# Fourier-domain channel mixing: 2D DFT, block MLP, soft shrink, inverse DFT

A Trainium2 kernel in raw Bass, and a series of changes to it. Each change is traced through the code, then its result is given.

The kernel walks 16 trips of two pairs; each pair `q` is one batch image and one 96-channel block, held in `xs[p]`. Vector folds mirrored rows. Activation and Vector transpose line groups into the five-slot `ring`, the tensor engine transforms each group into one PSUM bank, and both engines move the results into `ydg`. The tensor engine then mixes channels unit by unit, with Activation rounding and applying ReLU and Vector splitting remainders and shrinking. The inverse pass goes through `ring` again and ends in row transforms, whose halves Vector and Pool add and subtract back into `xs[p]` for the stores. Most handovers between engines are running semaphore counts that grow by a fixed amount per step; a few grow once per trip or are reached once at the start.

## The inputs

The reference program's inputs, by name, type and shape:

~~~text
x: float32 [4, 128, 128, 768]
L0_conv_w1: float32 [2, 8, 96, 96]
L0_conv_b1: float32 [2, 8, 96]
L0_conv_w2: float32 [2, 8, 96, 96]
L0_conv_b2: float32 [2, 8, 96]
~~~

## The kernel

This version passes the check below. Parts that the changes do not touch are left out, as marked.

~~~python
from contextlib import ExitStack
import concourse.bass as bass
from concourse import mybir
ACT = mybir.ActivationFunctionType
ALU = mybir.AluOpType
F32 = mybir.dt.float32
F32R = mybir.dt.float32r
B, H, W, C = 4, 128, 128, 768
NB = 8
CB = C // NB
LAMBD = 0.01
HC = H // 2 + 1
HS = H // 2 - 1
HALF = 64
KW = W // 2 + 1
PAIRS = 2
STEPS = B * NB // PAIRS
BIG = 128
SMALL = 2 * CB - BIG
CUT = BIG - CB
CG = 4
LINE_SIZES = [CG] * 22 + [2] * 4
LINE_GROUPS = [(sum(LINE_SIZES[:i]), n) for i, n in enumerate(LINE_SIZES)]
NG = len(LINE_GROUPS)
assert sum(LINE_SIZES) == CB and NG % 2 == 0
RING = 5
def packer_a(g):
    return "act" if g < RING + 2 or g % 3 == 2 else "dve"
def packer_h(g):
    if g < RING or g in (10, 16, 22):
        return "act"
    return "dve" if g % 2 else "pool"
def mover(g):
    return "dve" if g >= 4 and g % 2 else "act"
def upto(owner, g, who):
    return sum(owner(i) == who for i in range(g + 1))
PACKED_A = {who: upto(packer_a, NG - 1, who) for who in ("act", "dve")}
PACKED_H = {who: upto(packer_h, NG - 1, who) for who in ("act", "dve", "pool")}
MOVED = {who: upto(mover, NG - 1, who) for who in ("act", "dve")}
UNITS = [(g, g + 1) for g in range(0, NG, 2)]
NUNITS = len(UNITS)
UNIT_OF = {g: i for i, unit in enumerate(UNITS) for g in unit}
GROUP_PAIRS = ([[(6, 7), (8, 9), (10, 11), (12, 13)], [(0, 64), (14, 15), (16, 17), (18, 19)]]
               + [[(k + i, k + i + 1) for i in range(0, 8, 2)] for k in range(20, 60, 8)]
               + [[(60, 61), (62, 63)], [(2, 3), (4, 5)], [(1, None)]])
NU = len(GROUP_PAIRS)
EDGES = 1
PARTS = [(u, h) for u in range(NU) for h in range(-(-len(GROUP_PAIRS[u]) // 2))]
NP = len(PARTS)
LATE = 12
FOLD_ROWS = 10
FOLDS = -(-HALF // FOLD_ROWS)
FOLD_IN = {1: (0, 1, 2), 2: (3,), 3: (4,), 4: (5,), 5: (6,)}
HG = 5
NF = HC // HG
PLAIN = 4
HEAD = HG * PLAIN
TAIL = H - HEAD
FIRST_LINES = 20
STORE_AFTER = (1, 3, 5, 7, 9, 11, 12)
LOAD_ROWS = 16
PIECES = HALF // LOAD_ROWS
STORES = 2 * len(STORE_AFTER)
COLS = {}
_at = 0
for _name, _n in (("fwd_w", W), ("fwd_w_odd", W), ("fwd_h", H), ("inv_h", H), ("inv_w_even", W), ("inv_w_odd", W),
                  ("merge_even", H), ("merge_odd", H)):
    COLS[_name] = (_at, _at + _n)
    _at += _n
TABLE = _at
FWD = 2 * W
MIX = {}
# ... lines 73 to 77 left out
MIXED = _at
def transform_table():
    import numpy as np
    def cos(a, b):
        k = np.outer(a, b) % 128
        v = np.cos(2 * np.pi * k / 128)
        v[(k == 32) | (k == 96)] = 0.0
        return v
    def sin(a, b):
        return cos(a, b) * 0 + np.where(np.outer(a, b) % 64 == 0, 0.0, np.sin(2 * np.pi * (np.outer(a, b) % 128) / 128))
# ... lines 88 to 126 left out
    def part(name):
        a, b = MIX[name]
        return out[:, :, a:b]
# ... lines 130 to 144 left out
def build(nc, x, mix, table, out):
    with ExitStack() as ctx:
        def sb(name, shape, dt=F32):
            return ctx.enter_context(nc.sbuf_tensor(name, shape, dt))
        def sem(name):
            return ctx.enter_context(nc.semaphore(name))
        def base():
            return -(-nc.sbuf_base // 32) * 32
        def over(name, shape, dt, at, words):
            return nc.alloc_sbuf_tensor_at(name, shape, dt, offset=at + 4 * words)
# ... lines 155 to 187 left out
        ps = ctx.enter_context(nc.psum_tensor("ps", [128, 8, 512], F32))
# ... lines 189 to 235 left out
        y_plus = sem("y_plus")
        batch_ready = [sem(f"batch_ready{i}") for i in range(len(STORE_AFTER))]
        inv_hi_ready = sem("inv_hi_ready")
        inv_lo_ready = sem("inv_lo_ready")
# ... lines 240 to 244 left out
        line_sems = {"act": line_act, "dve": line_dve}
        def mat(name):
            a, b = COLS[name]
            return tab[:, a:b]
        def w1_parts(t):
            if t is w1lo:
                return tuple(t[:, a:a + BIG] for a in (MIX[n][0] for n in ("w1_small_small", "w1_big", "w1_small_big")))
            return t[:, 0:BIG], t[:, BIG:2 * BIG], t[:, 2 * BIG:3 * BIG]
        def w1_sources():
            a, b = MIX["w1_small_small"][0], MIX["w1_small_big"][0]
            return ((slice(a, a + 2 * BIG), slice(0, 2 * BIG)), (slice(b, b + BIG), slice(2 * BIG, 3 * BIG)))
        def mix_part(name):
            a, b = MIX[name]
            return wts[:, a:b]
        Z_BANK, BIG_BANK, SMALL_BANK, OUT_BANK = 0, 1, 3, 4
        E_BANK = OUT_BANK + 1
        ROW0_BANK = 4
        def line_bank(stage, g):
            return (g + ROW0_BANK + 1) % 8 if stage == 0 else g % 8
        def row_bank(g):
            return 2 * ((g + 1) % 4)
        def lines_before(q, stage, g):
            return 2 * NG * q + stage * NG + g
        def moved_count(q, g, who):
            return MOVED[who] * q + upto(mover, g, who)
        def wait_moved(engine, q, g):
            who = mover(g)
            engine.wait_ge(line_sems[who], moved_count(q, g, who))
        def batch_of(g):
            return next(i for i, last in enumerate(STORE_AFTER) if g <= last)
        def batch_part(g):
            return 2 if g == NF - 1 else 1
        def wait_batch(engine, q, g):
            engine.wait_ge(batch_ready[batch_of(g)], 2 * q + 4)
        def wait_unit(engine, q, g):
            engine.wait_ge(head_moved, NUNITS * q + UNIT_OF[g] + 1)
            engine.wait_ge(lo_moved, NUNITS * q + UNIT_OF[g] + 1)
        def line_moves(g):
            c, n = LINE_GROUPS[g]
            return (ydg[0:127, :, c:c + n],
                    ps[0:127, line_bank(0, g), 0:n * 128].rearrange("p (c k) -> p k c", c=n))
        def unit_parts(i):
            unit = UNITS[i]
# ... lines 288 to 294 left out
            def taken(t):
                t = t[:, :, c:c + m * n]
                return t if n == CG else t.rearrange("p k (b c) -> p k b c", b=m)
            return taken, d[:, 0:HEAD], d[:, HEAD:H]
        def ucopy_of(g):
            a, b = odd_rows(g)
            return ydg[:, a:b, :] if g < PLAIN else ucopy[:, a - HEAD:b - HEAD, :]
        def fold_rows(i):
            return max(FOLD_ROWS * i, 1), min(FOLD_ROWS * i + FOLD_ROWS, HALF)
        def line_pack_moves(p, g):
            c, n = LINE_GROUPS[g]
            return ring[g % RING][:, 0:n, 0:127], xs[p][:, 1:128, c:c + n].rearrange("p h c -> p c h")
        def pack_moves(g, a=0, b=128):
            c, n = LINE_GROUPS[g]
            return ring[g % RING][:, 0:n, a:b], ydg[:, a:b, c:c + n].rearrange("p k c -> p c k")
        def spectrum(kw):
            if kw in (0, KW - 1):
                return yedge, (0 if kw == 0 else 2)
            return ydg, 2 * kw
        def evens(u):
            return [a for a, _ in GROUP_PAIRS[u]]
        def odds(u):
            return [b for _, b in GROUP_PAIRS[u] if b is not None]
        def part_pairs(u, h):
            return GROUP_PAIRS[u][2 * h:2 * h + 2]
        def halves(u):
            return 2 if odds(u) else 1
        def part_at(u, h):
            return PARTS.index((u, h)) + 1
        def last_part(u):
            return part_at(u, (len(GROUP_PAIRS[u]) - 1) // 2)
        def z_bank(u, what):
            if u < 2 and what != 0:
                return OUT_BANK + 2 * u + (what == "small")
            return Z_BANK
        def out_set(u, h):
            return 1 if u == NU - 2 else h
        def out_banks(u, h):
            bank = OUT_BANK + 2 * out_set(u, h)
            return slice(bank, bank + 2)
        def set_before(u, h):
            return max([part_at(*o) for o in PARTS[:part_at(u, h) - 1] if out_set(*o) == out_set(u, h)], default=0)
        def small_rows(u):
            return BIG if odds(u) else SMALL
        def odd_rows(g):
            return max(HG * g, 1), min(HG * g + HG, H // 2)
        def mirror(t, a, b):
            return t[:, H - a:H - b:-1, :]
        with nc.Block() as block:
            @block.sync
            def _(sp):
                sp.dma_start(tab[:, 0:FWD], table[:, 0:FWD]).then_inc(fwd_loaded, 16)
                def load_x(n, b, p):
                    src = x[bass.ds(b, 1), :, :, bass.ds(n * CB, CB)].rearrange("o h w c -> (o w) h c")
                    for i in range(PIECES):
                        a, e = i * LOAD_ROWS, (i + 1) * LOAD_ROWS
                        for lo, hi in ((a, e + (e == HALF)), (H + 1 - e, H + 1 - max(a, 1))):
                            sp.dma_start(xs[p][:, lo:hi, :], src[:, lo:hi, :]).then_inc(x_loaded[p][i], 16)
                def load_weights(n):
                    sp.dma_start(wts[:], mix[bass.ds(n, 1)].rearrange("o p c -> (o p) c")).then_inc(weights_loaded, 16)
# ... lines 355 to 358 left out
                def step(t, last):
                    for p in range(PAIRS):
                        q = t * PAIRS + p
                        if p == PAIRS - 1 and not last:
                            sp.wait_ge(shrunk, NP * q + NP)
                            load_weights((q + 1) // B)
                        b = q % B
                        dst = out[bass.ds(b, 1), :, :, bass.ds(q // B * CB, CB)].rearrange("o h w c -> (o w) h c")
                        a = 0
                        for g in STORE_AFTER:
                            e = HG * (g + 1)
                            wait_batch(sp, q, g)
                            sp.dma_start(dst[:, a:e, :], xs[p][:, a:e, :]).then_inc(stored[p], 16)
                            lo, hi = H - min(e, H // 2) + 1, H - max(a, 1) + 1
                            sp.dma_start(dst[:, lo:hi, :], xs[p][:, lo:hi, :]).then_inc(stored[p], 16)
                            a = e
                        sp.wait_ge(stored[p], (t + 1) * 16 * STORES)
                        if not last:
                            load_x((q + PAIRS) // B, (q + PAIRS) % B, p)
                with sp.Fori(0, STEPS - 1) as t:
                    step(t, False)
                step(STEPS - 1, True)
            @block.tensor
            def _(pe):
                def forward_lines(q, p):
                    pe.wait_ge(uv_ready, NF * q + NF - 3)
                    wait_batch(pe, q - 1, PLAIN - 1)
                    pe.wait_ge(pairs_folded, FOLDS * (q + 1))
                    pe.matmul(ps[:, ROW0_BANK, 0:CB], mat("fwd_w"), xs[p][:, 0, :],
                              start=True, stop=True).then_inc(row0_done, 1)
                    for g in range(NG):
                        bank = line_bank(0, g)
                        if g == 7:
                            pe.wait_ge(row0_copied, q + 1)
                        elif g > 7:
                            wait_moved(pe, q, g - 8)
                        elif g % 2:
                            pe.wait_ge(uv_ready, NF * q + NF - 3 + (g + 1) // 2)
                        who = packer_a(g)
                        pe.wait_ge(line_pack_sems[who], PACKED_A[who] * q + upto(packer_a, g, who))
                        for j in range(LINE_GROUPS[g][1]):
                            o = ps[:, bank, j * 128:(j + 1) * 128]
                            slot = ring[g % RING][:, j, :]
                            pe.matmul(o[0:HALF], slot[:, 0:HALF], mat("fwd_w"), start=True, stop=True)
                            mm = pe.matmul(o[HALF:127], slot[:, HALF:127], mat("fwd_w_odd"), start=True, stop=True)
                        mm.then_inc(line_done, 1)
                def inverse_lines(q):
                    for g in range(NG):
                        if g >= 8:
                            wait_unit(pe, q, g - 8)
                        who = packer_h(g)
                        pe.wait_ge(pack_sems[who], PACKED_H[who] * q + upto(packer_h, g, who))
                        if g < RING:
                            pe.wait_ge(tail_packed, RING * q + g + 1)
                        for j in range(LINE_GROUPS[g][1]):
                            mm = pe.matmul(ps[:, line_bank(1, g), j * 128:(j + 1) * 128], ring[g % RING][:, j, :],
                                           mat("inv_h"), start=True, stop=True)
                        mm.then_inc(line_done, 1)
                def lines_moved(q):
                    for who in ("act", "dve"):
                        pe.wait_ge(line_sems[who], moved_count(q, NG - 1, who))
                def fwd_big(q, u, h):
                    if u == EDGES and h == 0:
                        pe.wait_ge(edges_copied, q + 1)
                    if h == 0 and u in (1, 2):
                        pe.wait_ge(zbig_ready, NP * q + part_at(u - 1, 0))
                    elif h == 0 and u > 2:
                        pe.wait_ge(zsmall_ready, NU * q + u)
                    elif u > 1:
                        pe.wait_ge(zbig_ready, NP * q + part_at(u, 0))
                    pairs = part_pairs(u, h)
# ... lines 430 to 471 left out
                def mix1_columns(q, u):
                    n = len(evens(u)) * H
                    for i in range(halves(u)):
                        mm = pe.matmul(ps[i * SMALL:(i + 1) * SMALL, SMALL_BANK, 0:n],
                                       mix_part("w1_big")[:, BIG:2 * CB], zbig[u % 2][:, i * n:(i + 1) * n],
                                       start=False, stop=True)
                    mm.then_inc(small_mixed, 1)
                def mix1_rows(q, u):
                    n = len(evens(u)) * H
                    hi, lo = w1_parts(w1hi)[2], w1_parts(w1lo)[2]
                    zh, zl = zsmall_hi[u % 2], zsmall_lo[u % 2]
                    for w, z, stop in ((lo, zh, False), (hi, zh, False), (hi, zl, True)):
                        for i in range(halves(u)):
                            half = slice(i * SMALL, (i + 1) * SMALL)
                            mm = pe.matmul(ps[:, BIG_BANK + i, 0:n], w[half], z[half, 0:n], start=False, stop=stop)
                    mm.then_inc(big_mixed, 1)
                def mix2_outputs(u, h):
                    for k in range(len(part_pairs(u, h))):
                        for i in range(halves(u)):
                            yield (ps[:, out_banks(u, h).start + i, k * 2 * CB:(k + 1) * 2 * CB], 2 * h + k, i, k == 0)
                def mix2_whole(q, u):
                    pe.wait_ge(hbig_ready, NU * q + u + 1)
                    n = len(evens(u))
                    for h in range(-(-n // 2)):
                        if set_before(u, h):
                            pe.wait_ge(bias_done, NP * q + set_before(u, h))
                        for o, pair, i, first in mix2_outputs(u, h):
                            k = i * n + pair
                            mm = pe.matmul(o, hbig[:, k * H:(k + 1) * H], mix_part("w2_big"),
                                           start=first, stop=False, skip_group_check=True)
                    mm.then_inc(hbig_read, 1)
                def mix2_rows(q, u):
                    pe.wait_ge(hsmall_ready, NU * q + u + 1)
                    for h in range(-(-len(evens(u)) // 2)):
                        for o, pair, i, _ in mix2_outputs(u, h):
                            half = slice(i * SMALL, (i + 1) * SMALL)
                            mm = pe.matmul(o, hsmall[half, pair * H:(pair + 1) * H], mix_part("w2_small")[half],
                                           start=False, stop=True, skip_group_check=True)
                        mm.then_inc(mix2_done, 1)
                def merge(q):
                    pe.wait_ge(shrunk, NP * q + part_at(EDGES, 0))
                    pe.wait_ge(bias_done, NP * q + part_at(NU - 3, 0))
                    o = ps[:, E_BANK, 0:2 * CB].rearrange("p (k c) -> p k c", k=2)
                    pe.matmul(o, mat("merge_even"), edge[:, :, 0:CB], start=True, stop=False)
                    pe.matmul(o, mat("merge_odd"), edge[:, :, CB:2 * CB], start=False, stop=True).then_inc(merge_done, 1)
                def keep_warm(q, n):
                    pe.wait_ge(zsmall_ready, NU * q + NU)
                    for i in range(n):
                        pe.matmul(ps[:, Z_BANK, 0:H], mat("inv_h"), mat("fwd_h"), start=True, stop=True)
                def split_rows(o, hi, lo, a, b, cols):
                    yh, yl = yhi[:, a:b, cols], ylo[:, a - HEAD:b - HEAD, cols]
                    pe.matmul(o, lo, yh, start=True, stop=False)
                    pe.matmul(o, hi, yh, start=False, stop=False)
                    return pe.matmul(o, hi, yl, start=False, stop=True)
                def odd_part(q, g, cols):
                    a, b = odd_rows(g)
                    o = ps[:, row_bank(g) + 1, 0:(b - a) * CB].rearrange("p (h c) -> p h c", c=CB)[:, :, cols]
                    return split_rows(o, odd_hi[:], odd_lo[:], HC + a - 1, HC + b - 1, cols)
                def even_part(q, g, cols):
                    o = ps[:, row_bank(g), 0:HG * CB].rearrange("p (h c) -> p h c", c=CB)[:, :, cols]
                    a, b = HG * g, HG * g + HG
                    if g < PLAIN:
                        return pe.matmul(o, mat("inv_w_even"), ydg[:, a:b, cols], start=True, stop=True)
                    return split_rows(o, even_hi[:], even_lo[:], a, b, cols)
                def rows(q, g):
                    if g >= 4:
                        pe.wait_ge(uv_ready, NF * q + NF + g - 3)
                    odd_part(q, g, slice(0, CB)).then_inc(v_done, 1)
                    even_part(q, g, slice(0, CB)).then_inc(u_done, 1)
                def first_rows(q):
                    c = LINE_GROUPS[FIRST_LINES][0]
                    wait_unit(pe, q, FIRST_LINES - 1)
                    pe.wait_ge(inv_lo_ready, 1)
                    odd_part(q, 0, slice(0, c))
                    even_part(q, 0, slice(0, c))
                    wait_unit(pe, q, NG - 1)
                    odd_part(q, 0, slice(c, CB)).then_inc(v_done, 1)
                    even_part(q, 0, slice(c, CB)).then_inc(u_done, 1)
                pe.wait_ge(fwd_loaded, 16)
                pe.wait_ge(cleared, 1)
                with pe.Fori(0, STEPS) as t:
                    for p in range(PAIRS):
                        q = t * PAIRS + p
                        forward_lines(q, p)
                        pe.wait_ge(table_loaded, 16)
                        lines_moved(q)
                        pe.wait_ge(row0_moved, 32 * (q + 1))
                        for it in range(NU):
                            fwd_big(q, it, 0)
                            if it == 1 and p == 0:
                                pe.wait_ge(signs_set, t + 1)
                                pe.wait_ge(w1lo_ready, t + 1)
                            if it == 1:
                                fwd_big(q, it, 1)
                            if it >= 1:
                                mix1_whole(q, it - 1)
                            if it != 1 and (it, 1) in PARTS:
                                fwd_big(q, it, 1)
                            if it >= 2:
# ... lines 571 to 576 left out
                                mix2_rows(q, it - 2)
                        mix2_whole(q, NU - 2)
                        mix2_rows(q, NU - 2)
                        mix1_whole(q, NU - 1)
                        mix1_columns(q, NU - 1)
                        mix1_rows(q, NU - 1)
                        merge(q)
                        mix2_whole(q, NU - 1)
                        mix2_rows(q, NU - 1)
                        keep_warm(q, 5)
                        inverse_lines(q)
                        first_rows(q)
                        for g in range(1, NF):
                            rows(q, g)
            @block.scalar
            def _(act):
                def pack_lines(q, p, g):
                    if g >= RING:
                        act.wait_ge(line_done, lines_before(q, 0, g - RING) + 1)
                    act.copy(*line_pack_moves(p, g)).then_inc(line_packed_act, 1)
                def pack(q, g):
                    act.wait_ge(line_done, lines_before(q, 1, g - RING) + 1)
                    act.copy(*pack_moves(g)).then_inc(packed_act, 1)
                def lines(q, p):
                    for g in range(NG):
                        if mover(g) == "act":
                            act.wait_ge(line_done, lines_before(q, 0, g) + 1)
                            act.copy(*line_moves(g)).then_inc(line_act, 1)
                        n = g + RING
                        if n < NG and packer_a(n) == "act":
                            pack_lines(q, p, n)
                def inverse_lines(q):
                    for g in range(NG):
                        n = g + RING
                        if n < NG and packer_h(n) == "act":
                            pack(q, n)
                        if g == UNITS[UNIT_OF[g]][-1]:
                            taken, head, tail = unit_parts(UNIT_OF[g])
                            act.wait_ge(line_done, lines_before(q, 1, g) + 1)
                            act.copy(taken(ydg[:, 0:HEAD, :]), head).then_inc(head_moved, 1)
                            act.copy(taken(yhi[:, HEAD:H, :]), tail).then_inc(hi_moved, 1)
                def move_row0(q):
                    act.wait_ge(row0_done, q + 1)
                    act.copy(row0[:], ps[:, ROW0_BANK, 0:CB]).then_inc(row0_copied, 1)
                    act.wait_ge(row0_copied, q + 1)
                    act.dma_start(ydg[127:128, :, :], row0[:]).then_inc(row0_moved, 16)
                    act.dma_start(yedge[127:128, 0:4:2, :],
                                  row0[0:2]).then_inc(row0_moved, 16)
                def early_pack(q, g):
                    act.wait_ge(shrunk, NP * q + last_part(NU - 3))
                    act.copy(*pack_moves(g, LATE, 128)).then_inc(packed_act, 1)
                def copy_big(q, u, h):
                    act.wait_ge(zbig_done, NP * q + part_at(u, h))
                    if u == 0 and h == 0:
                        act.wait_ge(y_plus, NF * q + NF)
                        wait_batch(act, q - 1, NF - 1)
                    if u >= 2:
                        act.wait_ge(big_mixed, NU * q + u - 1)
                    k, n, m = len(part_pairs(u, h)) * H, len(evens(u)) * H, halves(u)
                    dst = zbig[u % 2][:, 0:m * n].rearrange("p (i n) -> p i n", i=m)[:, :, 2 * h * H:2 * h * H + k]
                    act.copy(dst, ps[:, z_bank(u, h), 0:m * k].rearrange("p (i n) -> p i n", i=m)).then_inc(zbig_ready, 1)
                def round_big(q, u):
                    act.wait_ge(zbig_ready, NP * q + last_part(u))
                    if u:
                        act.wait_ge(split_read, NU * q + u)
                    n = halves(u) * len(evens(u)) * H
                    act.copy(zhi[:, 0:n], zbig[u % 2][:, 0:n]).then_inc(zhi_ready, 1)
                def round_small(q, u):
                    act.wait_ge(zsmall_done, NU * q + u + 1)
                    if u >= 2:
                        act.wait_ge(big_mixed, NU * q + u - 1)
                    n, r = len(GROUP_PAIRS[u]) * H, small_rows(u)
                    act.copy(zsmall_hi[u % 2][0:r, 0:n],
                             ps[0:r, z_bank(u, "small"), 0:n]).then_inc(zsmall_hi_ready, 1)
                def relu(q, u):
                    n, r, m = len(evens(u)) * H, small_rows(u), halves(u)
# ... lines 653 to 656 left out
                    act.activation(hbig[:, 0:m * n].rearrange("p (i n) -> p i n", i=m),
                                   ps[:, BIG_BANK:BIG_BANK + m, 0:n], ACT.Relu, bias=b1[:, 0:1]).then_inc(hbig_ready, 1)
                    act.wait_ge(small_mixed, NU * q + u + 1)
                    if u:
                        act.wait_ge(mix2_done, NP * q + last_part(u - 1))
                    act.activation(hsmall[0:r, 0:n], ps[0:r, SMALL_BANK, 0:n], ACT.Relu,
                                   bias=b1[0:r, 1:2]).then_inc(hsmall_ready, 1)
                def step(t, last):
                    for p in range(PAIRS):
                        q = t * PAIRS + p
                        move_row0(q)
                        lines(q, p)
                        if p == 0:
                            act.wait_ge(weights_loaded, (t + 1) * 16)
                            a, b = MIX["w1_big"][0], MIX["w2_big"][1]
                            w = wts[CB:BIG, a:b].rearrange("p (i c) -> p i c", i=2)[:, :, 0:CB]
                            act.mul(w, w, -1.0)
                            a = MIX["w1_small_big"][0]
                            w = wts[:, a:a + 2 * BIG].rearrange("p (i c) -> p i c", i=2)[:, :, 0:CB]
                            act.mul(w, w, -1.0).then_inc(signs_set, 1)
                            act.wait_ge(signs_set, t + 1)
                            for w, to in w1_sources():
                                mm = act.copy(w1hi[:, to], wts[:, w])
                            mm.then_inc(w1hi_ready, 1)
                        for it in range(NU + 1):
                            if it < NU:
                                for h in range(2):
                                    if (it, h) in PARTS:
                                        copy_big(q, it, h)
                                round_big(q, it)
                                round_small(q, it)
                            if it == NU:
                                early_pack(q, 0)
                            if it >= 1:
                                relu(q, it - 1)
                        early_pack(q, 1)
                        act.wait_ge(merge_done, q + 1)
                        act.copy(ydg[:, 0:2, :].rearrange("p k c -> p (k c)"),
                                 ps[:, E_BANK, 0:2 * CB]).then_inc(merged, 1)
                        for g in range(2, RING):
                            early_pack(q, g)
                        act.wait_ge(merged, q + 1)
                        act.wait_ge(shrunk, NP * q + NP)
                        inverse_lines(q)
                        if not (last and p == PAIRS - 1):
                            act.wait_ge(pairs_folded, FOLDS * (q + 2))
                            act.wait_ge(line_done, lines_before(q + 1, 0, 0))
                            for g in range(RING):
                                pack_lines(q + 1, 1 - p, g)
                act.wait_ge(cleared, 1)
                act.wait_ge(pairs_folded, FOLDS)
                for g in range(RING):
                    pack_lines(0, 0, g)
                act.wait_ge(table_loaded, 16)
                act.copy(odd_hi[:], mat("inv_w_odd"))
                act.copy(even_hi[:], mat("inv_w_even")).then_inc(inv_hi_ready, 1)
                with act.Fori(0, STEPS - 1) as t:
                    step(t, False)
                step(STEPS - 1, True)
            @block.vector
            def _(dve):
                def fold(q, p, i):
                    a, b = fold_rows(i)
                    xp, xm = xs[p][:, a:b, :], mirror(xs[p], a, b)
                    if i == FOLDS - 1:
                        edges = xs[p][:, 0:HALF + 1:HALF, :]
                        dve.tensor_tensor(edges, edges, edges, ALU.add)
                    dve.tensor_tensor(xp, xp, xm, ALU.add).then_inc(pair_sums, 1)
                    dve.wait_ge(pair_sums, FOLDS * q + i + 1)
                    dve.scalar_tensor_tensor(xm, xm, -2.0, xp, ALU.mult, ALU.add).then_inc(pairs_folded, 1)
                def pack_lines(q, p, g):
                    dve.wait_ge(line_done, lines_before(q, 0, g - RING) + 1)
                    dve.tensor_copy(*line_pack_moves(p, g)).then_inc(line_packed_dve, 1)
                def pack(q, g):
                    dve.wait_ge(line_done, lines_before(q, 1, g - RING) + 1)
                    dve.tensor_copy(*pack_moves(g)).then_inc(packed_dve, 1)
                def lines(q, p):
                    for g in range(NG):
                        if mover(g) == "dve":
                            dve.wait_ge(line_done, lines_before(q, 0, g) + 1)
                            dve.tensor_copy(*line_moves(g)).then_inc(line_dve, 1)
                        n = g + RING
                        if n < NG and packer_a(n) == "dve":
                            pack_lines(q, p, n)
                def inverse_lines(q):
                    for g in range(NG):
                        n = g + RING
                        if n < NG and packer_h(n) == "dve":
                            pack(q, n)
                        if g == UNITS[UNIT_OF[g]][-1]:
                            taken, _, tail = unit_parts(UNIT_OF[g])
                            dve.wait_ge(hi_moved, NUNITS * q + UNIT_OF[g] + 1)
                            dve.tensor_tensor(taken(ylo), tail, taken(yhi[:, HEAD:H, :]),
                                              ALU.subtract).then_inc(lo_moved, 1)
                def copy_edges(q):
                    for who in ("act", "dve"):
                        dve.wait_ge(line_sems[who], moved_count(q, NG - 1, who))
                    dve.tensor_copy(yedge[0:HALF, 0:4:2, :], ydg[0:HALF, 0:2, :])
                    dve.tensor_copy(yedge[HALF:127, 1:4:2, :], ydg[HALF:127, 0:2, :]).then_inc(edges_copied, 1)
                def split_weights(t):
                    dve.wait_ge(w1hi_ready, t + 1)
                    for w, to in w1_sources():
                        mm = dve.tensor_tensor(w1lo[:, w], wts[:, w], w1hi[:, to], ALU.subtract)
                    mm.then_inc(w1lo_ready, 1)
                def remainder(q, u):
                    dve.wait_ge(zhi_ready, NU * q + u + 1)
                    n = halves(u) * len(evens(u)) * H
                    dve.tensor_tensor(zlo[:, 0:n], zbig[u % 2][:, 0:n], zhi[:, 0:n], ALU.subtract).then_inc(zlo_ready, 1)
                    n, r = len(GROUP_PAIRS[u]) * H, small_rows(u)
                    dve.wait_ge(zsmall_hi_ready, NU * q + u + 1)
                    dve.tensor_tensor(zsmall_lo[u % 2][0:r, 0:n], ps[0:r, z_bank(u, "small"), 0:n],
                                      zsmall_hi[u % 2][0:r, 0:n], ALU.subtract).then_inc(zsmall_ready, 1)
                def shrink(q, u, h):
                    pairs, m = part_pairs(u, h), halves(u)
                    ne, at = len(pairs), part_at(u, h)
                    n = m * ne * 2 * CB
                    v, c = biased[at % 2][:, 0:n], clamped[:, 0:n]
                    def parts(t):
                        return t.rearrange("p (i k c) -> p i k c", i=m, c=2 * CB)
                    d = ps[:, out_banks(u, h), 0:ne * 2 * CB][:, 0:m].rearrange("p i (k c) -> p i k c", c=2 * CB)
                    b2 = mix_part("b2").rearrange("p (i k c) -> p i k c", i=1, k=1).broadcast_to([128, m, ne, 2 * CB])
                    dve.wait_ge(mix2_done, NP * q + at)
                    if at > 1:
                        dve.wait_ge(shrunk, NP * q + at - 1)
                    else:
                        wait_batch(dve, q - 1, NF - 1)
                    dve.tensor_tensor(parts(v), d, b2, ALU.add).then_inc(bias_done, 1)
                    dve.wait_ge(bias_done, NP * q + at)
                    dve.tensor_scalar(c, v, LAMBD, -LAMBD, ALU.min, ALU.max).then_inc(clamp_done, 1)
                    dve.wait_ge(clamp_done, NP * q + at)
                    first = 0
                    if (u, h) == (EDGES, 0):
                        dve.tensor_tensor(edge[:], parts(v)[:, :, 0, :], parts(c)[:, :, 0, :], ALU.subtract)
                        first = 1
                    lo = 2 * pairs[first][0]
                    dst = ydg[:, lo:lo + 2 * m * (ne - first), :].rearrange("p (k i r) c -> p i k (r c)", i=m, r=2)
                    dve.tensor_tensor(dst, parts(v)[:, :, first:ne, :], parts(c)[:, :, first:ne, :],
                                      ALU.subtract).then_inc(shrunk, 1)
                def add_halves(q, p, g):
                    a, b = odd_rows(g)
                    xm = mirror(xs[p], a, b)
                    u, v = (ps[:, row_bank(g) + i, 0:HG * CB].rearrange("p (h c) -> p h c", c=CB) for i in (0, 1))
                    dve.wait_ge(v_done, NF * q + g + 1)
                    dve.scalar_tensor_tensor(xm, xm, 0.5, v[:, 0:b - a, :], ALU.mult, ALU.add)
                    dve.wait_ge(u_done, NF * q + g + 1)
                    lo = a - HG * g
                    for h in (0, HALF):
                        if HG * g <= h < HG * g + HG:
                            dve.scalar_tensor_tensor(xs[p][:, h, :], xs[p][:, h, :], 0.5, u[:, h - HG * g, :],
                                                     ALU.mult, ALU.add)
                    dve.scalar_tensor_tensor(ucopy_of(g), xs[p][:, a:b, :], 0.5, u[:, lo:lo + b - a, :],
                                             ALU.mult, ALU.add).then_inc(uv_ready, 1)
                def wait_loaded(p, times, i):
                    a, b = fold_rows(i)
                    for piece in range(a // LOAD_ROWS, (b - 1) // LOAD_ROWS + 1):
                        dve.wait_ge(x_loaded[p][piece], times * 32)
                def fold_in(q, t, p, it):
                    for i in FOLD_IN[it]:
                        wait_loaded(1 - p, t + 1 + p, i)
                        fold(q + 1, 1 - p, i)
                def to_mixing(q, t, p):
                    lines(q, p)
                    copy_edges(q)
                    if p == 0:
                        split_weights(t)
                    remainder(q, 0)
                    remainder(q, 1)
                def step(t, last):
                    for p in range(PAIRS):
                        q = t * PAIRS + p
                        fold_next = not (last and p == PAIRS - 1)
                        if fold_next:
                            fold_in(q, t, p, 1)
                        for it in range(2, NU + 2):
                            if it < NU:
                                remainder(q, it)
                            for h in range(2):
                                if (it - 2, h) in PARTS:
                                    shrink(q, it - 2, h)
                            if it in FOLD_IN and fold_next:
                                fold_in(q, t, p, it)
                        dve.wait_ge(merged, q + 1)
                        dve.wait_ge(shrunk, NP * q + NP)
                        for g in range(RING):
                            dve.tensor_copy(*pack_moves(g, 0, LATE)).then_inc(tail_packed, 1)
                        inverse_lines(q)
                        for g in range(NF):
                            add_halves(q, p, g)
                        if fold_next:
                            to_mixing(q + 1, t + p, 1 - p)
                dve.memset(yedge[:], 0.0).then_inc(cleared, 1)
                dve.memset(clamped[0:1, 0:1], 0.0).then_inc(uv_ready, NF)
                dve.memset(clamped[0:1, 1:2], 0.0).then_inc(y_plus, NF)
                for i, ready in enumerate(batch_ready):
                    dve.memset(clamped[0:1, 2 + i:3 + i], 0.0).then_inc(ready, 2)
                dve.wait_ge(uv_ready, NF)
                dve.wait_ge(y_plus, NF)
                for ready in batch_ready:
                    dve.wait_ge(ready, 2)
# ... lines 856 to 861 left out
                dve.tensor_tensor(odd_lo[:], mat("inv_w_odd"), odd_hi[:], ALU.subtract)
                dve.tensor_tensor(even_lo[:], mat("inv_w_even"), even_hi[:], ALU.subtract).then_inc(inv_lo_ready, 1)
                with dve.Fori(0, STEPS - 1) as t:
                    step(t, False)
                step(STEPS - 1, True)
            @block.gpsimd
            def _(pool):
                def pack(q, g):
                    pool.wait_ge(line_seen, PACKED_H["pool"] * q + upto(packer_h, g, "pool"))
                    pool.wait_ge(line_done, lines_before(q, 1, g - RING) + 1)
                    pool.tensor_tensor(turn[:], turn[:], turn[:], ALU.mult).then_inc(line_seen, 1)
                    pool.tensor_copy(*pack_moves(g)).then_inc(packed_pool, 1)
                def add(q, p, g):
                    a, b = odd_rows(g)
                    pool.wait_ge(uv_ready, NF * q + NF + g + 1)
                    pool.tensor_tensor(xs[p][:, a:b, :], ucopy_of(g), mirror(xs[p], a, b), ALU.add).then_inc(y_plus, 1)
                def subtract(q, p, g):
                    a, b = odd_rows(g)
                    xm = mirror(xs[p], a, b)
                    pool.wait_ge(y_plus, NF * q + NF + g + 1)
                    pool.tensor_tensor(xm, ucopy_of(g), xm, ALU.subtract).then_inc(batch_ready[batch_of(g)], batch_part(g))
                def step(t):
                    for p in range(PAIRS):
                        q = t * PAIRS + p
                        for g in range(RING, NG):
                            if packer_h(g) == "pool":
                                pack(q, g)
                        for g in range(NF):
                            add(q, p, g)
                            subtract(q, p, g)
# ... lines 892 to 895 left out
def kernel(x, L0_conv_w1, L0_conv_b1, L0_conv_w2, L0_conv_b2):
# ... lines 897 to 903 left out
    args = [nc.dram_tensor(f"in_{name}", a.shape, mybir.dt.from_np(a.dtype), kind="ExternalInput").ap()
            for name, a in arrays.items()]
    out = nc.dram_tensor("out", (B, H, W, C), F32, kind="ExternalOutput").ap()
# ... lines 907 to 910 left out
~~~

## The check

Each version is built for the chip and then run in the instruction-level simulator with its race detector on. The run must end, and the outputs must be finite and agree with the reference within bounds. A version can fail by a data race (a PSUM bank conflict among them), a semaphore race, a deadlock, NaN or inf, wrong values, a read of memory that it has not written, or a refusal by the build. The simulator fills memory that was never written with NaN and refuses most reads of bytes that still belong to an earlier tile.

## Change 1, to the kernel above

~~~diff
--- before.py
+++ after.py
@@ -25,13 +25,17 @@
 assert sum(LINE_SIZES) == CB and NG % 2 == 0
 RING = 5
 def packer_a(g):
-    return "act" if g < RING + 2 or g % 3 == 2 else "dve"
+    if g < 18:
+        return "act" if g < RING + 2 or g % 3 else "dve"
+    return "act" if g % 3 == 2 else "dve"
 def packer_h(g):
     if g < RING or g in (10, 16, 22):
         return "act"
     return "dve" if g % 2 else "pool"
 def mover(g):
-    return "dve" if g >= 4 and g % 2 else "act"
+    if g < 14:
+        return "act" if g < 4 or g % 3 == 2 else "dve"
+    return "dve" if g % 2 else "act"
 def upto(owner, g, who):
     return sum(owner(i) == who for i in range(g + 1))
 PACKED_A = {who: upto(packer_a, NG - 1, who) for who in ("act", "dve")}
@@ -779,7 +783,7 @@
                     if at > 1:
                         dve.wait_ge(shrunk, NP * q + at - 1)
                     else:
-                        wait_batch(dve, q - 1, NF - 1)
+                        dve.wait_ge(y_plus, NF * q + NF)
                     dve.tensor_tensor(parts(v), d, b2, ALU.add).then_inc(bias_done, 1)
                     dve.wait_ge(bias_done, NP * q + at)
                     dve.tensor_scalar(c, v, LAMBD, -LAMBD, ALU.min, ALU.max).then_inc(clamp_done, 1)
@@ -806,6 +810,11 @@
                                                      ALU.mult, ALU.add)
                     dve.scalar_tensor_tensor(ucopy_of(g), xs[p][:, a:b, :], 0.5, u[:, lo:lo + b - a, :],
                                              ALU.mult, ALU.add).then_inc(uv_ready, 1)
+                def subtract(q, p, g):
+                    a, b = odd_rows(g)
+                    xm = mirror(xs[p], a, b)
+                    dve.wait_ge(y_plus, NF * q + NF + g + 1)
+                    dve.tensor_tensor(xm, ucopy_of(g), xm, ALU.subtract).then_inc(batch_ready[batch_of(g)], batch_part(g))
                 def wait_loaded(p, times, i):
                     a, b = fold_rows(i)
                     for piece in range(a // LOAD_ROWS, (b - 1) // LOAD_ROWS + 1):
~~~

The change reassigns `packer_a` and `mover` groups between Activation and Vector, makes the first `shrink` wait on `y_plus` instead of the last batch, and defines an uncalled Vector `subtract`. Two things are to be checked: whether the owners' counts still guard every `ring` slot and PSUM bank, and whether Pool's last `subtract` has finished with `ucopy` before `shrink` writes any bytes they share.

In `lines`, iteration `g` on either engine waits only for `line_done` at 52q+g+1, for its move of group g and for its pack of group g+5. That count means the tensor engine has read slot `g % 5`, which group g+5 reuses. The tensor engine's thresholds come from `upto` on the same functions, now 17 and 9 packs and 13 and 13 moves. Each owner works in ascending g, so a prefix count names the right group. Group g above 7 takes the bank of g-8 behind `wait_moved(pe, q, g - 8)`. Slots and banks stay guarded.

Pool's last `subtract` of step q-1 adds 2 to `batch_ready[6]`; `y_plus` counts adds only. But `copy_big(q, 0, 0)` on Activation executes `wait_batch(act, q - 1, NF - 1)`, 2q+2. `relu(q, 0)` follows it there and raises `hsmall_ready`, which `mix2_rows(q, 0)` awaits before raising `mix2_done`. The first `shrink` awaits `mix2_done` at 17q+1 before any write, so that `subtract` is already over.

Verdict: it passes the check.

Result: the version passed the check.

## Change 2, to the kernel above

~~~diff
--- before.py
+++ after.py
@@ -50,7 +50,7 @@
 LATE = 12
 FOLD_ROWS = 10
 FOLDS = -(-HALF // FOLD_ROWS)
-FOLD_IN = {1: (0, 1, 2), 2: (3,), 3: (4,), 4: (5,), 5: (6,)}
+FOLD_IN = {1: (0, 1), 2: (2,), 3: (3,), 4: (4,), 5: (5,), 6: (6,)}
 HG = 5
 NF = HC // HG
 PLAIN = 4
@@ -258,9 +258,10 @@
             return wts[:, a:b]
         Z_BANK, BIG_BANK, SMALL_BANK, OUT_BANK = 0, 1, 3, 4
         E_BANK = OUT_BANK + 1
-        ROW0_BANK = 4
+        ROW0_BANK = 2
+        FIRST_BANK = 5
         def line_bank(stage, g):
-            return (g + ROW0_BANK + 1) % 8 if stage == 0 else g % 8
+            return (g + FIRST_BANK) % 8 if stage == 0 else g % 8
         def row_bank(g):
             return 2 * ((g + 1) % 4)
         def lines_before(q, stage, g):
@@ -383,16 +384,11 @@
                 def forward_lines(q, p):
                     pe.wait_ge(uv_ready, NF * q + NF - 3)
                     wait_batch(pe, q - 1, PLAIN - 1)
-                    pe.wait_ge(pairs_folded, FOLDS * (q + 1))
-                    pe.matmul(ps[:, ROW0_BANK, 0:CB], mat("fwd_w"), xs[p][:, 0, :],
-                              start=True, stop=True).then_inc(row0_done, 1)
                     for g in range(NG):
                         bank = line_bank(0, g)
-                        if g == 7:
-                            pe.wait_ge(row0_copied, q + 1)
-                        elif g > 7:
+                        if g > 7:
                             wait_moved(pe, q, g - 8)
-                        elif g % 2:
+                        elif g % 2 and g < 7:
                             pe.wait_ge(uv_ready, NF * q + NF - 3 + (g + 1) // 2)
                         who = packer_a(g)
                         pe.wait_ge(line_pack_sems[who], PACKED_A[who] * q + upto(packer_a, g, who))
@@ -402,8 +398,14 @@
                             pe.matmul(o[0:HALF], slot[:, 0:HALF], mat("fwd_w"), start=True, stop=True)
                             mm = pe.matmul(o[HALF:127], slot[:, HALF:127], mat("fwd_w_odd"), start=True, stop=True)
                         mm.then_inc(line_done, 1)
+                def transform_row0(q, p):
+                    pe.wait_ge(pairs_folded, FOLDS * (q + 1))
+                    pe.matmul(ps[:, ROW0_BANK, 0:CB], mat("fwd_w"), xs[p][:, 0, :],
+                              start=True, stop=True).then_inc(row0_done, 1)
                 def inverse_lines(q):
                     for g in range(NG):
+                        if g == ROW0_BANK:
+                            pe.wait_ge(row0_copied, q + 2)
                         if g >= 8:
                             wait_unit(pe, q, g - 8)
                         who = packer_h(g)
@@ -583,7 +585,8 @@
                         merge(q)
                         mix2_whole(q, NU - 1)
                         mix2_rows(q, NU - 1)
-                        keep_warm(q, 5)
+                        keep_warm(q, 4)
+                        transform_row0(q + 1, 1 - p)
                         inverse_lines(q)
                         first_rows(q)
                         for g in range(1, NF):
@@ -615,9 +618,10 @@
                             act.wait_ge(line_done, lines_before(q, 1, g) + 1)
                             act.copy(taken(ydg[:, 0:HEAD, :]), head).then_inc(head_moved, 1)
                             act.copy(taken(yhi[:, HEAD:H, :]), tail).then_inc(hi_moved, 1)
-                def move_row0(q):
+                def copy_row0(q):
                     act.wait_ge(row0_done, q + 1)
                     act.copy(row0[:], ps[:, ROW0_BANK, 0:CB]).then_inc(row0_copied, 1)
+                def move_row0(q):
                     act.wait_ge(row0_copied, q + 1)
                     act.dma_start(ydg[127:128, :, :], row0[:]).then_inc(row0_moved, 16)
                     act.dma_start(yedge[127:128, 0:4:2, :],
@@ -664,7 +668,6 @@
                 def step(t, last):
                     for p in range(PAIRS):
                         q = t * PAIRS + p
-                        move_row0(q)
                         lines(q, p)
                         if p == 0:
                             act.wait_ge(weights_loaded, (t + 1) * 16)
@@ -693,6 +696,8 @@
                         act.wait_ge(merge_done, q + 1)
                         act.copy(ydg[:, 0:2, :].rearrange("p k c -> p (k c)"),
                                  ps[:, E_BANK, 0:2 * CB]).then_inc(merged, 1)
+                        act.wait_ge(row0_moved, 32 * (q + 1))
+                        copy_row0(q + 1)
                         for g in range(2, RING):
                             early_pack(q, g)
                         act.wait_ge(merged, q + 1)
@@ -703,10 +708,16 @@
                             act.wait_ge(line_done, lines_before(q + 1, 0, 0))
                             for g in range(RING):
                                 pack_lines(q + 1, 1 - p, g)
+                            act.wait_ge(v_done, NF * q + NF)
+                            act.wait_ge(u_done, NF * q + NF)
+                            wait_batch(act, q, PLAIN - 1)
+                            move_row0(q + 1)
                 act.wait_ge(cleared, 1)
                 act.wait_ge(pairs_folded, FOLDS)
                 for g in range(RING):
                     pack_lines(0, 0, g)
+                copy_row0(0)
+                move_row0(0)
                 act.wait_ge(table_loaded, 16)
                 act.copy(odd_hi[:], mat("inv_w_odd"))
                 act.copy(even_hi[:], mat("inv_w_even")).then_inc(inv_hi_ready, 1)
@@ -827,6 +838,8 @@
                         fold_next = not (last and p == PAIRS - 1)
                         if fold_next:
                             fold_in(q, t, p, 1)
+                        else:
+                            dve.memset(clamped[0:1, 0:1], 0.0).then_inc(pairs_folded, FOLDS)
                         for it in range(2, NU + 2):
                             if it < NU:
                                 remainder(q, it)
~~~

The change moves the row-zero transform to the end of the preceding step's mixing, in bank 2, splits `copy_row0` from `move_row0`, and spreads `FOLD_IN` over one more iteration. Two things are to be checked: whether each `row0_done` count that `copy_row0` awaits is reached by a matmul not depending on that copy, and whether bank 2 is free from `transform_row0` until `copy_row0` ends.

`row0_done` gains one from each `transform_row0`, and the tensor engine's call is `transform_row0(q + 1, 1 - p)`, behind all the mixing of step q. Activation, ahead of its loop, packs groups 0 to 4 and enters `copy_row0(0)`, which waits for `row0_done` at 1. The tensor engine begins step 0 with that count at 0. In `forward_lines` it passes groups 0 to 4 on five counts of `line_packed_act`. Group 5 has `packer_a(5)` equal to "act", so it needs a sixth. That pack belongs to `lines(0, 0)`, which Activation issues behind `copy_row0(0)`. Activation waits for a row-zero matmul, and the tensor engine cannot reach its first one without Activation's sixth pack. `line_done` stops at 5 and the circle is closed.

For bank 2, `mix2_whole(q, NU - 1)` awaits `hbig_ready` at 10q+10, after the `relu` reads of banks 1 and 2, and `inverse_lines` awaits `row0_copied` at q+2 before group 2. That place is ordered, but step 0 never gets there.

Verdict: it deadlocks.

Result: the version deadlocked.

~~~text
DeadlockException: Deadlock detected!
simulate(): machine quiescent with 52 timeline(s) still parked — deadlock:
  core 0 I-2986: parked on SemWait { wait: SyncWait { sync_type: semaphore, id: 115, ant_name: Some("row0_done"), wait_mode: sem_ge_imm, wait_value: Some(1), wait_reg: None }, receive_overhead_ns: 8 }
  core 0 I-2988: parked on DeviceAcquire { device: Engine { engine: Activation, component: WAIT_STAGE }, role: OTHER, parts: DeviceParts { mask: 65535, mode: 0 } }
  core 0 I-4482: parked on SemWait { wait: SyncWait { sync_type: semaphore, id: 122, ant_name: Some("line_done"), wait_mode: sem_ge_imm, wait_value: Some(6), wait_reg: None }, receive_overhead_ns: 7 }
  core 0 I-4484: parked on DeviceAcquire { device: Engine { engine: DVE, component: WAIT_STAGE }, role: OTHER, parts: DeviceParts { mask: 65535, mode: 0 } }
[cut]
~~~

## Change 3, on top of change 1

~~~diff
--- before.py
+++ after.py
@@ -783,7 +783,7 @@
                     if at > 1:
                         dve.wait_ge(shrunk, NP * q + at - 1)
                     else:
-                        dve.wait_ge(y_plus, NF * q + NF)
+                        wait_batch(dve, q - 1, NF - 1)
                     dve.tensor_tensor(parts(v), d, b2, ALU.add).then_inc(bias_done, 1)
                     dve.wait_ge(bias_done, NP * q + at)
                     dve.tensor_scalar(c, v, LAMBD, -LAMBD, ALU.min, ALU.max).then_inc(clamp_done, 1)
@@ -810,11 +810,6 @@
                                                      ALU.mult, ALU.add)
                     dve.scalar_tensor_tensor(ucopy_of(g), xs[p][:, a:b, :], 0.5, u[:, lo:lo + b - a, :],
                                              ALU.mult, ALU.add).then_inc(uv_ready, 1)
-                def subtract(q, p, g):
-                    a, b = odd_rows(g)
-                    xm = mirror(xs[p], a, b)
-                    dve.wait_ge(y_plus, NF * q + NF + g + 1)
-                    dve.tensor_tensor(xm, ucopy_of(g), xm, ALU.subtract).then_inc(batch_ready[batch_of(g)], batch_part(g))
                 def wait_loaded(p, times, i):
                     a, b = fold_rows(i)
                     for piece in range(a // LOAD_ROWS, (b - 1) // LOAD_ROWS + 1):
~~~

The change restores the first `shrink`'s wait on the previous step's last batch and removes the uncalled Vector `subtract`, keeping the reassigned `packer_a` and `mover` groups. Two things are to be checked: whether that wait orders Pool's last reads of `ucopy` before `shrink` writes any bytes they share, and whether the new owners' counts guard every `ring` slot and PSUM bank without a circular wait.

Batch 6 holds only group 12, and `batch_part(12)` is 2. With the seed of 2, `wait_batch(dve, q - 1, NF - 1)` asks for 2q+2, the value left by step q-1's last `subtract`. The Trainium skill's "GPSIMD Engine Reference" says a Pool core starts an instruction once it has finished its share of the one before, so completion of group 12 on all cores covers the earlier reads of `ucopy`. The wait stands ahead of the first write in `shrink`. Pool's chain reaches back through `y_plus` and `uv_ready` to `add_halves(q - 1, 1 - p, 12)`, which Vector issues before `to_mixing`, so Vector does not wait on itself.

Group 9 is Vector's first pack, made in iteration 4 of `lines` after `line_done` reaches 52q+5; the tensor engine awaits `line_packed_dve` at 9q+1. Group 12 reuses bank 1 of group 4, whose mover is Vector, and awaits `line_dve` at 13q+1. In general group g needs a pack from iteration g-5 and a move from iteration g-8, and those wait only for groups up to g-5. Indices always fall, so no circle forms.

Verdict: it passes the check.

Result: the version passed the check.

## Change 4, to the kernel above

~~~diff
--- before.py
+++ after.py
@@ -50,7 +50,7 @@
 LATE = 12
 FOLD_ROWS = 10
 FOLDS = -(-HALF // FOLD_ROWS)
-FOLD_IN = {1: (0, 1, 2), 2: (3,), 3: (4,), 4: (5,), 5: (6,)}
+FOLD_IN = {1: (0, 1), 2: (2,), 3: (3,), 4: (4,), 5: (5,), 6: (6,)}
 HG = 5
 NF = HC // HG
 PLAIN = 4
@@ -258,9 +258,10 @@
             return wts[:, a:b]
         Z_BANK, BIG_BANK, SMALL_BANK, OUT_BANK = 0, 1, 3, 4
         E_BANK = OUT_BANK + 1
-        ROW0_BANK = 4
+        ROW0_BANK = 2
+        FIRST_BANK = 5
         def line_bank(stage, g):
-            return (g + ROW0_BANK + 1) % 8 if stage == 0 else g % 8
+            return (g + FIRST_BANK) % 8 if stage == 0 else g % 8
         def row_bank(g):
             return 2 * ((g + 1) % 4)
         def lines_before(q, stage, g):
@@ -383,16 +384,11 @@
                 def forward_lines(q, p):
                     pe.wait_ge(uv_ready, NF * q + NF - 3)
                     wait_batch(pe, q - 1, PLAIN - 1)
-                    pe.wait_ge(pairs_folded, FOLDS * (q + 1))
-                    pe.matmul(ps[:, ROW0_BANK, 0:CB], mat("fwd_w"), xs[p][:, 0, :],
-                              start=True, stop=True).then_inc(row0_done, 1)
                     for g in range(NG):
                         bank = line_bank(0, g)
-                        if g == 7:
-                            pe.wait_ge(row0_copied, q + 1)
-                        elif g > 7:
+                        if g > 7:
                             wait_moved(pe, q, g - 8)
-                        elif g % 2:
+                        elif g % 2 and g < 7:
                             pe.wait_ge(uv_ready, NF * q + NF - 3 + (g + 1) // 2)
                         who = packer_a(g)
                         pe.wait_ge(line_pack_sems[who], PACKED_A[who] * q + upto(packer_a, g, who))
@@ -402,8 +398,14 @@
                             pe.matmul(o[0:HALF], slot[:, 0:HALF], mat("fwd_w"), start=True, stop=True)
                             mm = pe.matmul(o[HALF:127], slot[:, HALF:127], mat("fwd_w_odd"), start=True, stop=True)
                         mm.then_inc(line_done, 1)
+                def transform_row0(q, p):
+                    pe.wait_ge(pairs_folded, FOLDS * (q + 1))
+                    pe.matmul(ps[:, ROW0_BANK, 0:CB], mat("fwd_w"), xs[p][:, 0, :],
+                              start=True, stop=True).then_inc(row0_done, 1)
                 def inverse_lines(q):
                     for g in range(NG):
+                        if g == ROW0_BANK:
+                            pe.wait_ge(row0_copied, q + 2)
                         if g >= 8:
                             wait_unit(pe, q, g - 8)
                         who = packer_h(g)
@@ -549,6 +551,7 @@
                     even_part(q, 0, slice(c, CB)).then_inc(u_done, 1)
                 pe.wait_ge(fwd_loaded, 16)
                 pe.wait_ge(cleared, 1)
+                transform_row0(0, 0)
                 with pe.Fori(0, STEPS) as t:
                     for p in range(PAIRS):
                         q = t * PAIRS + p
@@ -583,7 +586,8 @@
                         merge(q)
                         mix2_whole(q, NU - 1)
                         mix2_rows(q, NU - 1)
-                        keep_warm(q, 5)
+                        keep_warm(q, 4)
+                        transform_row0(q + 1, 1 - p)
                         inverse_lines(q)
                         first_rows(q)
                         for g in range(1, NF):
@@ -615,9 +619,10 @@
                             act.wait_ge(line_done, lines_before(q, 1, g) + 1)
                             act.copy(taken(ydg[:, 0:HEAD, :]), head).then_inc(head_moved, 1)
                             act.copy(taken(yhi[:, HEAD:H, :]), tail).then_inc(hi_moved, 1)
-                def move_row0(q):
+                def copy_row0(q):
                     act.wait_ge(row0_done, q + 1)
                     act.copy(row0[:], ps[:, ROW0_BANK, 0:CB]).then_inc(row0_copied, 1)
+                def move_row0(q):
                     act.wait_ge(row0_copied, q + 1)
                     act.dma_start(ydg[127:128, :, :], row0[:]).then_inc(row0_moved, 16)
                     act.dma_start(yedge[127:128, 0:4:2, :],
@@ -664,7 +669,6 @@
                 def step(t, last):
                     for p in range(PAIRS):
                         q = t * PAIRS + p
-                        move_row0(q)
                         lines(q, p)
                         if p == 0:
                             act.wait_ge(weights_loaded, (t + 1) * 16)
@@ -693,6 +697,8 @@
                         act.wait_ge(merge_done, q + 1)
                         act.copy(ydg[:, 0:2, :].rearrange("p k c -> p (k c)"),
                                  ps[:, E_BANK, 0:2 * CB]).then_inc(merged, 1)
+                        act.wait_ge(row0_moved, 32 * (q + 1))
+                        copy_row0(q + 1)
                         for g in range(2, RING):
                             early_pack(q, g)
                         act.wait_ge(merged, q + 1)
@@ -703,10 +709,16 @@
                             act.wait_ge(line_done, lines_before(q + 1, 0, 0))
                             for g in range(RING):
                                 pack_lines(q + 1, 1 - p, g)
+                            act.wait_ge(v_done, NF * q + NF)
+                            act.wait_ge(u_done, NF * q + NF)
+                            wait_batch(act, q, PLAIN - 1)
+                            move_row0(q + 1)
                 act.wait_ge(cleared, 1)
                 act.wait_ge(pairs_folded, FOLDS)
                 for g in range(RING):
                     pack_lines(0, 0, g)
+                copy_row0(0)
+                move_row0(0)
                 act.wait_ge(table_loaded, 16)
                 act.copy(odd_hi[:], mat("inv_w_odd"))
                 act.copy(even_hi[:], mat("inv_w_even")).then_inc(inv_hi_ready, 1)
@@ -827,6 +839,8 @@
                         fold_next = not (last and p == PAIRS - 1)
                         if fold_next:
                             fold_in(q, t, p, 1)
+                        else:
+                            dve.memset(clamped[0:1, 0:1], 0.0).then_inc(pairs_folded, FOLDS)
                         for it in range(2, NU + 2):
                             if it < NU:
                                 remainder(q, it)
~~~

The change computes row zero one step ahead in bank 2, with one `transform_row0(0, 0)` before the loop, splits `copy_row0` from `move_row0`, and respreads `FOLD_IN`. Two things are to be checked: whether all readers of partition 127 of `ydg` and `yedge` have finished before `move_row0` overwrites it, and whether bank 2 is free from `transform_row0` until `copy_row0` ends.

`move_row0(q + 1)` follows waits for `v_done` and `u_done` at 13q+13 and for `batch_ready[1]` at 2q+4. The first two counts come with `rows(q, 12)`. The Trainium skill's "TensorE: Matmul & The Clock Gate" has matmuls complete in program order, so the mixing matmuls and `even_part` have read `ydg` and `yedge`. `first_rows` had awaited every unit, hence every inverse pack out of `ydg`. Pool reads `ydg` through `ucopy_of(g)` for groups 0 to 3, and batch 1 closes with the `subtract` of group 3. Partition 127 has no reader left.

Before `transform_row0(q + 1, 1 - p)`, `mix2_whole(q, NU - 1)` awaits `hbig_ready` at 10q+10, so `relu` has left bank 2. `keep_warm` uses bank 0; line groups 0 and 1 use banks 0 and 1; group 2 awaits `row0_copied` at q+2, the count of `copy_row0(q + 1)`. For the call before the loop, forward group 5 takes bank 2. Its pack is Activation's sixth, behind `move_row0(0)`, which awaits `row0_copied` at 1. Bank 2 is exclusive throughout.

Verdict: it passes the check.

Result: the version passed the check.

## Change 5, on top of change 4

~~~diff
--- before.py
+++ after.py
@@ -586,8 +586,7 @@
                         merge(q)
                         mix2_whole(q, NU - 1)
                         mix2_rows(q, NU - 1)
-                        keep_warm(q, 4)
-                        transform_row0(q + 1, 1 - p)
+                        keep_warm(q, 5)
                         inverse_lines(q)
                         first_rows(q)
                         for g in range(1, NF):
~~~

The change replaces `keep_warm(q, 4)` and the in-loop `transform_row0(q + 1, 1 - p)` with `keep_warm(q, 5)`, keeping the `transform_row0` before the loop. Two things are to be checked: whether the fifth `keep_warm` matmul writes `Z_BANK` only while no other engine uses it, and whether `row0_done` reaches the count that `copy_row0(q + 1)` awaits in every step.

`keep_warm` opens with `pe.wait_ge(zsmall_ready, NU * q + NU)`. That count comes from `remainder(q, 9)`, Vector's read of `z_bank(9, "small")`, which is bank 0, and it had itself awaited `round_small(q, 9)` on Activation. Bank 0 is next written by group 0 of `inverse_lines`, on the same tensor engine. A fifth matmul there is as well ordered as the fourth.

`row0_done` gains one from each `transform_row0`. The call before `pe.Fori` brings it to 1, which satisfies `copy_row0(0)`; the call inside the loop is gone. In step 0 Activation makes `early_pack` of groups 0 and 1, copies the merged edge, and enters `copy_row0(1)`, which awaits `row0_done` at 2. The tensor engine runs inverse groups 0 and 1, taking `line_done` to 28. At `g == ROW0_BANK` it awaits `row0_copied` at 2, while `copy_row0(0)` has left it at 1. The missing count belongs to `copy_row0(1)`, parked on a matmul that the tensor engine's loop does not issue. Both engines stop inside step 0.

Verdict: it deadlocks.

Result: the version deadlocked.

~~~text
DeadlockException: Deadlock detected!
simulate(): machine quiescent with 12 timeline(s) still parked — deadlock:
  The program has branches, so an instruction said to be still to come may never run.
  Core 0: ACT is stuck at I-3334 (TensorCopy, kernel.py:623): row0_done (Sem115) is 1 and must be >= 2. Everything found on this core that adds to it has run; PE I-446 (Matmult, kernel.py:403) is the last in program order.
  Core 0: PL is stuck at I-6267 (TensorTensor, kernel.py:885): line_done (Sem122) is 28 and must be >= 30. PE I-476 (Matmult, kernel.py:399) adds 1 on each pass of its loop, and PE is stuck in that loop at I-1420; 103 more instructions would add to it.
  Core 0: SP is stuck at I-6550 (FusedRegOps, just before kernel.py:372): batch_ready0 (Sem156) is 2 and must be >= 
~~~
